# A change to a kernel

A Trainium2 kernel in raw Bass. Each change is traced through the code before it is run; then its result is given, and at the end why.

## The inputs

From the reference program:

~~~python
kernel_name = 'mk_recurrent_d1_jaxref_r8_073b31'
_drawn_inputs = setup_inputs
def setup_inputs(seed: int=0):
    np.random.seed(seed)
    _w = jnp.asarray
    def _L0_attn_setup():
        import jax, jax.numpy as jnp
        import numpy as np
        D_MODEL = 256
        NHEAD = 16
        LN_EPS = 1e-05
        key = jax.random.key(seed)
        ks = jax.random.split(key, 6)
        scale = 1.0 / np.sqrt(D_MODEL)
        return {'x': jax.random.normal(ks[0], (4, 512, D_MODEL), dtype=jnp.float32), 'Wq': jax.random.normal(ks[1], (D_MODEL, D_MODEL), dtype=jnp.float32) * scale, 'Wv': jax.random.normal(ks[2], (D_MODEL, D_MODEL), dtype=jnp.float32) * scale, 'Wg': jax.random.normal(ks[3], (D_MODEL, D_MODEL), dtype=jnp.float32) * scale, 'Wo': jax.random.normal(ks[4], (D_MODEL, D_MODEL), dtype=jnp.float32) * scale, 'beta': jnp.full((NHEAD,), -0.2, dtype=jnp.float32), 'ln_g': jnp.ones((D_MODEL,), dtype=jnp.float32), 'ln_b': jnp.zeros((D_MODEL,), dtype=jnp.float32)}
    _L0_attn_in = _L0_attn_setup()
    def _L0_ffn_setup():
        import jax, jax.numpy as jnp
        import numpy as np
        NUM_EXPERTS = 8
        TOP_K = 2
        key = jax.random.key(seed)
        ks = jax.random.split(key, 5)
        B, L, D, H = (2, 256, 256, 512)
        return {'layer_input': jax.random.normal(ks[0], (B, L, D), jnp.float32), 'router_weight': jax.random.normal(ks[1], (NUM_EXPERTS, D), jnp.float32) * 0.02, 'w_in': jax.random.normal(ks[2], (NUM_EXPERTS, 2 * H, D), jnp.float32) * 0.02, 'w_out': jax.random.normal(ks[3], (NUM_EXPERTS, D, H), jnp.float32) * 0.02, 'bias': jax.random.normal(ks[4], (D,), jnp.float32) * 0.02}
    _L0_ffn_in = _L0_ffn_setup()
    _d = {'L0_attn_x': _L0_attn_in['x'], 'L0_attn_Wq': _L0_attn_in['Wq'], 'L0_attn_Wv': _L0_attn_in['Wv'], 'L0_attn_Wg': _L0_attn_in['Wg'], 'L0_attn_Wo': _L0_attn_in['Wo'], 'L0_attn_beta': _L0_attn_in['beta'], 'L0_attn_ln_g': _L0_attn_in['ln_g'], 'L0_attn_ln_b': _L0_attn_in['ln_b'], 'L0_ffn_router_weight': _L0_ffn_in['router_weight'], 'L0_ffn_w_in': _L0_ffn_in['w_in'], 'L0_ffn_w_out': _L0_ffn_in['w_out'], 'L0_ffn_bias': _L0_ffn_in['bias']}
    _x0 = _d['L0_attn_x']
    _d['L0_attn_x'] = jax.random.normal(jax.random.fold_in(jax.random.key(seed), 1), (8, 512, 256), dtype=_x0.dtype)
    del _x0
    return _d
def setup_inputs(seed=0):
    import zlib
    import numpy as np
    out = dict(_drawn_inputs(seed))
    spreads = {'L0_attn_beta': (-0.20000000298023224, 0.6),
     'L0_attn_ln_g': (1.0, 0.6),
     'L0_attn_ln_b': (0.0, 0.8)}
    factors = {'L0_attn_Wq': 6.976,
     'L0_attn_Wv': 6.883,
     'L0_attn_Wg': 7.312,
     'L0_attn_Wo': 6.877,
     'L0_ffn_router_weight': 8.0,
     'L0_ffn_w_in': 8.0,
     'L0_ffn_w_out': 8.0,
     'L0_ffn_bias': 37.82}
    for name, (base, spread) in spreads.items():
        noise = np.random.default_rng([zlib.crc32(name.encode()), seed]).standard_normal(out[name].shape)
        drawn = base * np.exp(spread * noise) if base else spread * noise
        out[name] = jnp.asarray(drawn.astype(out[name].dtype))
    for name, factor in factors.items():
        out[name] = (out[name] * factor).astype(out[name].dtype)
    return out
~~~

## The kernel

This version passes the check below. Parts that the changes do not touch are left out, as marked.

~~~python
from contextlib import ExitStack
import numpy as np
import concourse.bass as bass
from concourse import mybir
F32, F16, I32 = mybir.dt.float32, mybir.dt.float16, mybir.dt.int32
ALU, ACT, AX = mybir.AluOpType, mybir.ActivationFunctionType, mybir.AxisListType
P = 128
B, S, D = 8, 512, 256
T = B * S
NT = T // P
KD = D // P
TPC = S // P
CH = B
NH = 16
E, HID, TOPK = 8, 512, 2
# ... lines 16 to 22 left out
ROW = D + META
EW = KD * 2 * HID + KH * D
EARLY = 6
CONVERT = 6
PIECES = 4
# ... lines 28 to 33 stand in the diff
WSCALE = 16.0
EPS = 1e-5
MASKED = -3.0e38
# ... lines 37 to 43 stand in the diff
    with eng.Fori(peeled, end - stride + 1, stride) as i:
        body(i)
def build(nc, x, wq, wv, wg, wo, beta, ln_g, ln_b, router, w_exp, bias, out):
    ctx = ExitStack()
    with ctx:
        def sb(name, shape, dt=F32):
            return ctx.enter_context(nc.sbuf_tensor(name, shape, dt))
# ... lines 51 to 54 left out
        w_raw = sb("w_raw", [P, E * EW])
        w_hi = w_raw[:, 0:E * EW // 2].bitcast(F16)
        w_lo = w_raw[:, E * EW // 2:E * EW].bitcast(F16)
        xst = w_raw[:, E * EW - NT * D:E * EW].rearrange("p (t d) -> p t d", d=D)
        rows_raw = sb("rows_raw", [P, NT * ROW])
        rows = rows_raw[:, :].rearrange("p (t r) -> p t r", r=ROW)
        xs_raw = sb("xs_raw", [P, NT * D])
        xnT = xs_raw[:, :].bitcast(F16).rearrange("p (c q n) -> p c q n", c=CH, q=2 * KD)
        s_all = xs_raw[:, :].rearrange("p (t d) -> p t d", d=D)
        WORK = 5 * KD * S + X_EARLY * TPC * D
        work = sb("work", [P, WORK])
# ... lines 66 to 75 left out
        x_early = work[:, at[0]:WORK].rearrange("p (t d) -> p t d", d=D)
# ... lines 77 to 95 left out
        y_in = [part(w_raw, TPC * TOPK * D).rearrange("p (t c d) -> p t c d", t=TPC, c=TOPK)
                for _ in range(CH)]
        x_late = part(w_raw, (CH - X_EARLY) * TPC * D).rearrange("p (t d) -> p t d", d=D)
        assert at[0] <= E * EW
        res = [a[:, :, 0, :] for a in y_in]
# ... lines 101 to 105 left out
        by_tile, by_expert = ((NT, E), "te"), ((GROUPS, E, GT), "get")
        e_of, lg_lo, lg, lg2, cand = [routing(*by_tile) for _ in range(5)]
        oh = [routing(*by_tile) for _ in range(TOPK)]
        run, slot_of = [routing(*by_expert) for _ in range(2)]
        seg = routing((E, GT), "et")
# ... lines 111 to 118 left out
        before = routing((P,), "k", dt=F16, words=P // 2)
# ... lines 120 to 123 left out
        wat_hi = sb("wat_hi", [P, 4, KD, D], F16)
        wat_lo = sb("wat_lo", [P, 4, KD, D], F16)
        rt_st = sb("rt_st", [P, KD, E])
        rt = sb("rt", [P, KD, 2, E], F16)
        ident32 = sb("ident32", [P, P])
        fill32 = sb("fill32", [P, ROW])
# ... lines 130 to 138 stand in the diff
        blk_row = sb("blk_row", [1, BLOCKS], I32)
        pos_i = [sb(f"pos_i{c}", [P, NT], I32) for c in range(TOPK)]
        bankA, bankB, bankC, bankD = [
            ctx.enter_context(nc.psum_tensor(f"bank{n}", [P, 2, 512], F32)) for n in "ABCD"]
        AB = [bankA, bankB]
# ... lines 144 to 147 left out
        x_loaded = [sem(f"x_loaded{i}") for i in range(2)]
# ... lines 149 to 151 left out
        consts, pool_step = sem("consts"), sem("pool_step")
# ... lines 153 to 155 left out
        bn_done, x_var, x_rstd, x_norm = map(sem, ("bn_done", "x_var", "x_rstd", "x_norm"))
        xt_ps, xt_hi_ready, xt_lo_ready = map(sem, ("xt_ps", "xt_hi_ready", "xt_lo_ready"))
        logits_done, lg_lo_ready, route_step, chosen_ready, ranks_done = map(
            sem, ("logits_done", "lg_lo_ready", "route_step", "chosen_ready", "ranks_done"))
# ... lines 160 to 168 left out
        w_hi_ready, w_lo_ready = sem("w_hi_ready"), sem("w_lo_ready")
        x_early_loaded, x_late_loaded = sem("x_early_loaded"), sem("x_late_loaded")
# ... lines 171 to 176 left out
        y_loaded = [sem(f"y_loaded{c}") for c in range(CH)]
        moe_sum, moe_silu, gated, res_ready, late_ready = map(
            sem, ("moe_sum", "moe_silu", "gated", "res_ready", "late_ready"))
        stored = sem("stored")
        x_v = x.rearrange("(t p) d -> p t d", p=P)
# ... lines 182 to 187 left out
        def _(sp):
            def load_x(g):
                for i in range(2):
                    if not isinstance(g, int) or g >= 2:
                        sp.wait_ge(x_loaded[i], g * 8)
                    sp.dma_start(xst[:, bass.ds(g * TPC + i * TPC, TPC), :],
                                 x_v[:, bass.ds(g * TPC + i * TPC, TPC), :]).then_inc(x_loaded[i], 16)
            repeat(sp, 2, CH, 2, load_x)
            def load_w(c):
                for i in range(PIECES):
                    if not isinstance(c, int) or i >= STAGES:
# ... lines 199 to 205 stand in the diff
            for e in range(E):
# ... lines 207 to 214 stand in the diff
                if not isinstance(b, int) or b >= 2:
                    sp.wait_ge(slot_t_ps, b - 1)
                    sp.wait_ge(meta_ready, b - 1)
                row = sp.value_load(blk_row[0:1, bass.ds(b, 1)], min_val=0, max_val=E * REGION // P)
                sp.dma_start(slot_in[i], slots_v[:, bass.ds(row, SB), :]).then_inc(slot_loaded[i], 16)
# ... lines 220 to 222 left out
            repeat(sp, 2, BLOCKS - 1, 2, two)
            load_slots(BLOCKS - 1, (BLOCKS - 1) % 2)
            sp.wait_ge(y_scattered[0], 16 * SB * ((BLOCKS + 1) // 2))
            sp.wait_ge(y_scattered[1], 16 * SB * (BLOCKS // 2))
            for c in range(CH):
                sp.dma_start(y_in[c], y_v[:, c * TPC:(c + 1) * TPC, :, :]).then_inc(y_loaded[c], 16)
# ... lines 229 to 238 stand in the diff
        def _(pool):
            n = [0]
            def step(ins):
                n[0] += 1
# ... lines 243 to 246 left out
            pool.nop().then_inc(consts, 1)
            pool.memset(neg_half[:, :], -0.5)
            pool.memset(spare[:, :], 0.0)
# ... lines 250 to 256 left out
            pool.nop().then_inc(consts, 1)
            def rstd(i, var_ready, count, out_ready):
                pool.wait_ge(var_ready, count)
                pool.tensor_scalar(stat[i][:, 2, :], mv[i][:, :, 0], -1.0, None, ALU.mult)
                step(pool.tensor_scalar(stat[i][:, 0, :], mv[i][:, :, 1], EPS, None, ALU.add))
# ... lines 262 to 269 stand in the diff
                      allow_small_or_imprecise_dtypes=True)
            pool.iota(blk_of[:, :], [[1, BLOCKS]], base=0, channel_multiplier=0,
                      allow_small_or_imprecise_dtypes=True)
            pool.iota(region[:, :], [[REGION, E]], base=0, channel_multiplier=0,
                      allow_small_or_imprecise_dtypes=True)
# ... lines 275 to 283 stand in the diff
                    bounds_check=SLOTS - 1, oob_is_err=False).then_inc(rows_scattered, 16)
            scatters = [(pos_i[k][:, t:t + 1], rows[:, t, :]) for t in range(NT) for k in range(TOPK)]
            def scatter(first, end):
                for a in range(first, end):
                    slot, row = scatters[a]
                    if a % (TOPK * GT) == 0:
                        pool.wait_ge(routed, a // (TOPK * GT) + 1)
                    pool.indirect_dma_start(
                        out=slots_dram, out_offset=bass.IndirectOffsetOnAxis(slot, 0), in_=row, in_offset=None,
                        bounds_check=SLOTS - 1, oob_is_err=False).then_inc(rows_scattered, 16)
            done = SCATTERS_FIRST
            scatter(0, done)
            for c in range(EARLY):
# ... lines 297 to 303 stand in the diff
            def meta(b, i, first):
                pool.wait_ge(slot_loaded[i], b * 8 + 16 if i == 0 else b * 8 + 8)
                if not first:
                    pool.wait_ge(y_sb, b - 1)
                    pool.wait_ge(y_scattered[i], b * 16 if i == 0 else b * 16 - 16)
                e_b = blk_e[:, bass.ds(b, 1)].to_broadcast([P, SB])
# ... lines 310 to 312 left out
                pool.tensor_tensor(spare[:, i:i + 1], spare[:, 6:7], spare[:, 6:7], ALU.add)
# ... lines 314 to 320 left out
                pool.tensor_tensor(gate_c[i][:, :], gate_c[i][:, :], slot_in[i][:, :, D + 2], ALU.add)
                pool.tensor_copy(dest[i][:, :], dest_f[i][:, :]).then_inc(meta_ready, 1)
            def scatter_y(b, i):
                pool.wait_ge(y_sb, b + 1)
                pool.wait_ge(meta_ready, b + 1)
                pool.tensor_tensor(spare[:, 2 + i:3 + i], spare[:, 6:7], spare[:, 6:7], ALU.add)
                for s in range(SB):
                    pool.indirect_dma_start(
                        out=y_dram, out_offset=bass.IndirectOffsetOnAxis(dest[i][:, s:s + 1], 0),
                        in_=ys[i][:, s, :], in_offset=None,
                        bounds_check=ROWS_OUT - 1, oob_is_err=False).then_inc(y_scattered[i], 16)
            pool.wait_ge(rows_scattered, 16 * N_SCATTERS)
# ... lines 333 to 335 left out
            with pool.Fori(2, BLOCKS - 2, 2) as b:
# ... lines 337 to 339 left out
                scatter_y(b, 0)
            meta(BLOCKS - 1, 0, False)
            scatter_y(BLOCKS - 2, 1)
            scatter_y(BLOCKS - 1, 0)
# ... lines 344 to 358 stand in the diff
            act.dma_start(rt_st[:, :, :], router).then_inc(rt_loaded, 16)
            for n, a in enumerate((wq, wv, wg, wo)):
                act.dma_start(wat_st[:, n, :, :], a.rearrange("(k p) d -> p k d", p=P))\
# ... lines 362 to 374 stand in the diff
                                          bias=stat[i][:, 2, j % TPC:j % TPC + 1],
                                          scale=stat[i][:, 1, j % TPC:j % TPC + 1])
                last.then_inc(x_norm, 1)
            def high_xt(g, i):
                act.wait_ge(xt_ps, g + 1)
                act.activation(xnT[:, g, 0:KD, :], AB[i][:, :, :], ACT.Copy).then_inc(xt_hi_ready, 1)
            def route(g):
                tiles = slice(g * GT, (g + 1) * GT)
                act.wait_ge(logits_done, (g + 1) * GC)
                act.activation(lg_lo[:, tiles, :], logits_ps[:, tiles, 1, :], ACT.Copy).then_inc(lg_lo_ready, 1)
            def route_gates(g):
# ... lines 386 to 394 stand in the diff
                if g == GC + 2:
                    route_gates(0)
            high_xt(CH - 1, 1)
            route(1)
            route_gates(1)
            def affine(c):
                act.wait_ge(zt_ps, c)
                if not isinstance(c, int) or c >= 2:
# ... lines 403 to 406 left out
            def split_p(c):
                if not isinstance(c, int) or c >= 2:
# ... lines 409 to 412 left out
            def convert_w(c, i):
                act.wait_ge(wst_loaded[i % STAGES], c * (PIECES // STAGES * 16) + (i // STAGES * 16 + 16))
                act.activation(w_hi[:, bass.ds((c * PIECES + i) * PIECE, PIECE)], wst[:, i % STAGES, :],
                               ACT.Copy, scale=WSCALE).then_inc(w_hi_ready, 1)
            def keep_s(c):
                act.wait_ge(o_ps, c)
# ... lines 419 to 425 stand in the diff
                    split_p(c)
                act.wait_ge(g_ps, c + 1)
                if later:
                    act.wait_ge(p_ready, KD * c)
# ... lines 430 to 435 stand in the diff
                for j in range(TPC):
                    last = act.activation(z[:, j, :], bankD[:, j // 2, j % 2 * D:j % 2 * D + D],
                                          ACT.Identity, bias=stat[0][:, 2, j:j + 1],
                                          scale=stat[0][:, 1, j:j + 1])
                last.then_inc(z_ready, 1)
                if later:
                    keep_s(c)
            repeat(act, 1, CONVERT, 1, recur)
            for c in range(CONVERT, EARLY):
                recur(c, convert=False)
# ... lines 446 to 450 left out
            def halves(b, i, first, last=False):
                for j in range(2):
# ... lines 453 to 457 left out
                    act.activation(sil[j], AB[j][:, :, 0:BLOCK], ACT.Silu,
                                   scale=1.0 / WSCALE).then_inc(sil_ready, 1)
                    act.wait_ge(g_ready, b * 2 + j + 1)
                    if first < 0:
                        act.wait_ge(y_ps, b - 1)
                    act.activation(g_hi[i][:, 2 * j:2 * j + 2, :], g32[j], ACT.Copy)\
# ... lines 464 to 469 stand in the diff
            act.activation(half_bias, half_bias, ACT.Copy, scale=0.5).then_inc(bias_halved, 1)
            halves(1, 1, 0)
            with act.Fori(2, BLOCKS - 2, 2) as b:
# ... lines 473 to 489 stand in the diff
        def _(dve):
            n = [0]
            def step(ins):
                n[0] += 1
                ins.then_inc(route_step, 1)
                dve.wait_ge(route_step, n[0])
            dve.wait_ge(rt_hi, 1)
            dve.scalar_tensor_tensor(rt[:, :, 1, :], rt_st[:, :, :], WSCALE, rt[:, :, 0, :],
                                     ALU.mult, ALU.subtract).then_inc(rt_split, 1)
# ... lines 499 to 517 stand in the diff
            def low_xt(g, i):
                dve.wait_ge(xt_hi_ready, g + 1)
# ... lines 520 to 527 stand in the diff
            def choose(g):
                tiles = slice(g * GT, (g + 1) * GT)
                def by_token(a):
                    return a[:, tiles].unsqueeze(2).to_broadcast([P, GT, E])
                lg_g, lg2_g, cand_g, e_g = lg[:, tiles, :], lg2[:, tiles, :], cand[:, tiles, :], e_of[:, tiles, :]
                dve.wait_ge(lg_lo_ready, g + 1)
                dve.wait_ge(consts, 3)
                step(dve.tensor_tensor(lg_g, logits_ps[:, tiles, 0, :], lg_lo[:, tiles, :], ALU.add))
                for c, src in enumerate((lg_g, lg2_g)):
                    step(dve.tensor_reduce(top[c][:, tiles], src, AX.X, ALU.max))
                    step(dve.tensor_tensor(cand_g, src, by_token(top[c]), ALU.is_equal))
                    step(dve.scalar_tensor_tensor(cand_g, cand_g, -16.0, e_g, ALU.mult, ALU.add))
                    step(dve.tensor_reduce(least[c][:, tiles], cand_g, AX.X, ALU.min))
                    step(dve.tensor_tensor(oh[c][:, tiles, :], cand_g, by_token(least[c]), ALU.is_equal))
                    if c == 0:
                        step(dve.scalar_tensor_tensor(lg2_g, oh[0][:, tiles, :], MASKED, lg_g,
                                                      ALU.mult, ALU.add))
                dve.tensor_tensor(chosen[:, g, :, :].rearrange("p e t -> p t e"), oh[0][:, tiles, :],
# ... lines 546 to 560 stand in the diff
                for c in range(TOPK):
                    step(dve.tensor_tensor(cand_g, oh[c][:, tiles, :], slot_g.rearrange("p e t -> p t e"),
                                           ALU.mult))
                    step(dve.tensor_reduce(pos[c][:, tiles], cand_g, AX.X, ALU.add))
                    dve.tensor_copy(pos_i[c][:, tiles], pos[c][:, tiles])
                dve.tensor_copy(rows[:, tiles, D], least[0][:, tiles])
                dve.tensor_copy(rows[:, tiles, D + 3], tok_row[:, tiles])
                dve.wait_ge(th_ready, g + 1)
                dve.tensor_scalar(rows[:, tiles, D + 1], th[:, tiles], 1.0 / WSCALE, None, ALU.mult)
                dve.tensor_scalar(rows[:, tiles, D + 2], th[:, tiles], -0.5 / WSCALE, 0.5 / WSCALE,
                                  ALU.mult, ALU.add).then_inc(routed, 1)
# ... lines 572 to 586 stand in the diff
                step(dve.tensor_single_scalar(n_blk_i[:, :], n_blk_i[:, :], BLOCK.bit_length() - 1,
                                              ALU.logical_shift_right))
                step(dve.tensor_copy(n_blk[:, :], n_blk_i[:, :]))
                step(dve.tensor_tensor_scan(blk_end[:, :], seg[:, 0, 1:E + 1], n_blk[:, :], 0.0,
                                            ALU.mult, ALU.add))
                by_block = [P, BLOCKS, E]
                step(dve.tensor_tensor(blk_le[:, :, :], blk_end[:, :].unsqueeze(1).to_broadcast(by_block),
                                       blk_of[:, :].unsqueeze(2).to_broadcast(by_block), ALU.is_le))
                dve.tensor_tensor(blk_n[:, :, :], blk_le[:, :, :], n_blk[:, :].unsqueeze(1).to_broadcast(by_block),
                                  ALU.mult)
                step(dve.tensor_reduce(blk_e8[:, :], blk_le[:, :, :], AX.X, ALU.add))
                step(dve.tensor_reduce(blk_s[:, :], blk_n[:, :, :], AX.X, ALU.add))
                step(dve.tensor_tensor(blk_row_f[:, :], blk_of[:, :], blk_s[:, :], ALU.subtract))
                step(dve.scalar_tensor_tensor(blk_row_f[:, :], blk_e8[:, :], float(REGION // BLOCK), blk_row_f[:, :],
                                              ALU.mult, ALU.add))
                dve.tensor_scalar(blk_row[:, :], blk_row_f[0:1, :], float(SB), float(E * REGION // P), ALU.mult, ALU.min)
                step(dve.tensor_single_scalar(blk_e8[:, :], blk_e8[:, :], float(E - 1), ALU.min))
                dve.tensor_single_scalar(blk_off[:, :], blk_e8[0:1, :], float(EW), ALU.mult)
                dve.tensor_single_scalar(blk_e[:, :], blk_e8[:, :], -16.0, ALU.add)
                dve.tensor_tensor(pad_row[:, :], region[0:1, :], n_e[0:1, :], ALU.add).then_inc(blocks_ready, 1)
            dve.wait_ge(lam_ready, 1)
            def recur(c, convert=True):
                later = not isinstance(c, int) or c >= 1
                dve.wait_ge(v_ps, c + 1)
                if later:
                    dve.wait_ge(yt_ps, c)
                for m in range(KD):
# ... lines 614 to 619 stand in the diff
                   .then_inc(prod_ready, 1)
# ... lines 621 to 627 stand in the diff
                else:
                    dve.wait_ge(x_var, CH)
                for j in range(TPC):
                    last = dve.bn_stats(bn[0][:, j, :], bankD[:, j // 2, j % 2 * D:j % 2 * D + D])
                last.then_inc(ybn_done, 1)
                dve.wait_ge(ybn_done, c + 1)
                if later:
                    dve.wait_ge(y_rstd, c)
                dve.memset(spare[:, 4:5], 0.0)
# ... lines 637 to 642 stand in the diff
                    dve.scalar_tensor_tensor(w_lo[:, piece], wst[:, i % STAGES, :], WSCALE, w_hi[:, piece],
                                             ALU.mult, ALU.subtract).then_inc(w_lo_ready, 1)
            def times_gate(c):
                for m in range(KD):
                    dve.wait_ge(w_ready, KD * (c - 1) + m + 1)
# ... lines 648 to 654 left out
            repeat(dve, 1, CONVERT, 1, recur)
            for c in range(CONVERT, EARLY):
                recur(c, convert=False)
            dve.wait_ge(rows_scattered, 16 * N_SCATTERS)
# ... lines 659 to 669 left out
            def gate_y(b, i, first):
# ... lines 671 to 674 left out
                for s in range(SB):
                    last = dve.scalar_tensor_tensor(ys[i][:, s, :], bankC[:, i, s * D:s * D + D],
                                                    gate_c[i][:, s:s + 1], half_bias,
                                                    ALU.mult, ALU.add)
# ... lines 679 to 689 left out
            with dve.Fori(2, BLOCKS - 2, 2) as b:
# ... lines 691 to 697 left out
            def sum_y(c):
                dve.wait_ge(y_loaded[c], 16)
                dve.tensor_tensor(res[c], y_in[c][:, :, 0, :], y_in[c][:, :, 1, :], ALU.add)\
                   .then_inc(moe_sum, 1)
            def finish(c):
                dve.wait_ge(moe_silu, c + 1)
# ... lines 704 to 723 stand in the diff
        @block.tensor
        def _(pe):
            def three(out_ap, pairs, hi_l, lo_l, hi_r, lo_r):
                todo = [(a(k), b(k)) for k in pairs for a, b in ((hi_l, hi_r), (hi_l, lo_r), (lo_l, hi_r))]
                for n, (lhsT, rhs) in enumerate(todo):
                    last = pe.matmul(out_ap, lhsT, rhs, start=(n == 0), stop=(n == len(todo) - 1))
                return last
            pe.wait_ge(consts, 2)
            def transpose_x(g, i):
                pe.wait_ge(x_norm, g + 1)
                if g >= 2:
                    pe.wait_ge(xt_lo_ready, g - 1)
                for j in range(TPC):
                    for k in range(KD):
                        last = pe.transpose(AB[i][:, k, j * P:j * P + P],
                                            rows[:, g * TPC + j, k * P:k * P + P], ident32[:, :])
                last.then_inc(xt_ps, 1)
            def route_x(g):
                pe.wait_ge(xt_lo_ready, g + 1)
                for j in range(TPC):
                    dst = logits_ps[:, g * TPC + j, :, :].rearrange("p h e -> p (h e)")
# ... lines 745 to 749 left out
            def count_ranks(g):
                pe.wait_ge(chosen_ready, g + 1)
                chosen_g = chosen[:, g, :, :].rearrange("p e t -> p (e t)")
                pe.matmul(rank_ps[:, g, :, :].rearrange("p e t -> p (e t)"), before[:, :], chosen_g,
                          start=True, stop=True)
                pe.matmul(total_ps[:, g, :, :].rearrange("p e t -> p (e t)"), ones16[:, :], chosen_g,
                          start=True, stop=True).then_inc(ranks_done, 1)
            transpose_x(0, 0)
            pe.wait_ge(rt_split, 1)
            for g in range(1, CH):
                transpose_x(g, g % 2)
                if g == GC + 1:
                    count_ranks(0)
                route_x(g - 1).then_inc(logits_done, 1)
            route_x(CH - 1).then_inc(logits_done, 1)
            def project(bank, a, c):
                for m in range(KD):
                    last = three(bank[:, m, :], range(KD),
                                 lambda k: wat_hi[:, a, k, m * P:m * P + P],
                                 lambda k: wat_lo[:, a, k, m * P:m * P + P],
                                 lambda k: xnT[:, bass.ds(c, 1), k, :].rearrange("p a n -> p (a n)"),
                                 lambda k: xnT[:, bass.ds(c, 1), KD + k, :].rearrange("p a n -> p (a n)"))
                return last
            def transpose_z(c, after_blocks=False):
# ... lines 774 to 776 left out
                for j in range(TPC):
# ... lines 778 to 781 left out
            def project_out(c):
                pe.wait_ge(p_lo_ready, KD * c)
                for j in range(TPC):
# ... lines 785 to 791 left out
            def recur(c, after_blocks=False):
                later = not isinstance(c, int) or c >= 1
                if after_blocks:
                    pe.wait_ge(g_ready, 2 * BLOCKS)
                    pe.wait_ge(y_sb, BLOCKS)
# ... lines 797 to 809 stand in the diff
                pe.wait_ge(prod_ready, c + 1)
                if later:
                    pe.wait_ge(w_ready, KD * c)
                for j in range(TPC):
                    for m in range(KD):
                        last = pe.transpose(bankD[:, j // 2, j % 2 * D + m * P:j % 2 * D + m * P + P],
                                            states[:, m, j * P:j * P + P], ident32[:, :])
                last.then_inc(yt_ps, 1)
                if later:
                    pe.wait_ge(gate_ready, c + 1)
                    project_out(c)
            repeat(pe, 1, EARLY, 1, recur)
            def weights_at(b):
                return pe.value_load(blk_off[0:1, bass.ds(b, 1)], min_val=0, max_val=(E - 1) * EW)
# ... lines 824 to 832 left out
            def hidden(b, i, j, off, first):
                if not first:
                    pe.wait_ge(g_ready, b * 2 - 1 + j)
                for m in (2 * j, 2 * j + 1):
                    for half in range(2):
                        col = half * HID + m * P
                        last = three(AB[j][:, m % 2, half * BLOCK:half * BLOCK + BLOCK], range(KD),
                                     lambda k: w_hi[:, bass.ds(off + (k * 2 * HID + col), P)],
                                     lambda k: w_lo[:, bass.ds(off + (k * 2 * HID + col), P)],
# ... lines 842 to 844 left out
            def outputs(b, i, off, first):
# ... lines 846 to 848 left out
                for s in range(SB):
                    last = three(bankC[:, i, s * D:s * D + D], range(KH),
                                 lambda k: g_hi[i][:, k, s * P:s * P + P],
                                 lambda k: g_lo[i][:, k, s * P:s * P + P],
                                 lambda k: w_hi[:, bass.ds(off + (KD * 2 * HID + k * D), D)],
                                 lambda k: w_lo[:, bass.ds(off + (KD * 2 * HID + k * D), D)])
# ... lines 855 to 864 left out
            pe.wait_ge(w_lo_ready, CONVERT * PIECES)
            pe.wait_ge(z_ready, EARLY)
            pe.wait_ge(s_ready, EARLY - 1)
# ... lines 868 to 870 left out
            with pe.Fori(2, BLOCKS - 2, 2) as b:
# ... lines 872 to 875 left out
            recur(EARLY, True)
            for c in range(EARLY + 1, CH):
                recur(c)
            transpose_z(CH)
            project_out(CH)
_OUT_SHAPE = (B, S, D)
def kernel(L0_attn_x, L0_attn_Wq, L0_attn_Wv, L0_attn_Wg, L0_attn_Wo, L0_attn_beta, L0_attn_ln_g,
# ... lines 883 to 892 left out
    arrays = {
# ... lines 894 to 896 left out
        "beta": column(np.repeat(np.asarray(L0_attn_beta), D // NH)),
# ... lines 898 to 910 left out
~~~

## The check

Each version is built for the chip and then run in the instruction-level simulator with its race detector on. The run must end, and the outputs must be finite and agree with the reference within bounds. A version can fail by a data race, a semaphore race, a deadlock, NaN or inf, wrong values, a read of memory that it has not written, or a refusal by the build. The simulator fills memory that was never written with NaN and refuses most reads of bytes that still belong to an earlier tile.

## Change 1, to the kernel above

~~~diff
--- before.py
+++ after.py
@@ -28,6 +28,8 @@
 PIECE = E * EW // (CONVERT * PIECES)
 STAGES = 4
 X_EARLY = 4
+AHEAD = 4
+X_POOL = 6
 GROUPS = 2
 GT = NT // GROUPS
 GC = CH // GROUPS
@@ -37,7 +39,8 @@
 ROWS_OUT = TOPK * T
 NO_ROW = float(ROWS_OUT + 1)
 N_SCATTERS = TOPK * NT
-SCATTERS_FIRST = 22
+SCATTERS_FIRST = 18
+SCATTERS_EACH = 11
 def repeat(eng, peeled, end, stride, body):
     for i in range(0, peeled, stride):
         body(i)
@@ -130,9 +133,9 @@
         cols = sb("cols", [P, 4, KD])
         neg_half = sb("neg_half", [P, TPC])
         spare = sb("spare", [P, 7])
-        bn = [sb(f"bn{i}", [P, TPC, 6]) for i in range(2)]
-        mv = [sb(f"mv{i}", [P, TPC, 2]) for i in range(2)]
-        stat = [sb(f"stat{i}", [P, 3, TPC]) for i in range(2)]
+        bn = [sb(f"bn{i}", [P, TPC, 6]) for i in range(AHEAD)]
+        mv = [sb(f"mv{i}", [P, TPC, 2]) for i in range(AHEAD)]
+        stat = [sb(f"stat{i}", [P, 3, TPC]) for i in range(AHEAD)]
         pad_row = sb("pad_row", [1, E], I32)
         blk_e = sb("blk_e", [P, BLOCKS])
         blk_off = sb("blk_off", [1, BLOCKS], I32)
@@ -199,7 +202,7 @@
                         sp.wait_ge(w_lo_ready, c * PIECES + (i + 1 - STAGES))
                     sp.dma_start(wst[:, i % STAGES, :], w_exp_v[:, bass.ds(c * PIECES + i, 1), :].rearrange(
                         "p a w -> p (a w)")).then_inc(wst_loaded[i % STAGES], 16)
-            repeat(sp, 1, CONVERT, 1, load_w)
+            load_w(0)
             sp.wait_ge(blocks_ready, 1)
             no_tokens = fill32[:, :].unsqueeze(1).to_broadcast([P, SB, ROW])
             sp.dma_start(slots_v[:, E * REGION // P:, :], no_tokens).then_inc(pads_filled, 16)
@@ -207,8 +210,8 @@
                 row = sp.value_load(pad_row[0:1, e:e + 1], min_val=0, max_val=SLOTS - BLOCK)
                 sp.dma_start(slots_dram[bass.ds(row, BLOCK), :].rearrange("(s p) r -> p s r", p=P),
                              no_tokens).then_inc(pads_filled, 16)
-            sp.wait_ge(w_lo_ready, CONVERT * PIECES)
-            sp.dma_start(x_early, x_v[:, 0:X_EARLY * TPC, :]).then_inc(x_early_loaded, 16)
+            with sp.Fori(1, CONVERT) as c:
+                load_w(c)
             sp.wait_ge(pads_filled, 16 * (E + 1))
             sp.wait_ge(rows_scattered, 16 * N_SCATTERS)
             def load_slots(b, i):
@@ -229,10 +232,10 @@
                 if c == X_EARLY - 1:
                     sp.dma_start(x_late, x_v[:, X_EARLY * TPC:, :]).then_inc(x_late_loaded, 16)
             for c in range(CH):
-                if c < X_EARLY:
+                if c < X_POOL:
                     sp.wait_ge(res_ready, c + 1)
                 else:
-                    sp.wait_ge(late_ready, c + 1 - X_EARLY)
+                    sp.wait_ge(late_ready, c + 1 - X_POOL)
                 sp.dma_start(out_v[:, c * TPC:(c + 1) * TPC, :], res[c]).then_inc(stored, 16)
             sp.wait_ge(stored, 16 * CH)
         @block.gpsimd
@@ -262,8 +265,8 @@
                 step(pool.tensor_tensor(stat[i][:, 1, :], stat[i][:, 0, :], neg_half[:, :], ALU.pow))
                 pool.tensor_tensor(stat[i][:, 2, :], stat[i][:, 2, :], stat[i][:, 1, :],
                                    ALU.mult).then_inc(out_ready, 1)
-            rstd(0, x_var, 1, x_rstd)
-            rstd(1, x_var, 2, x_rstd)
+            for g in range(AHEAD - 1):
+                rstd(g, x_var, g + 1, x_rstd)
             pool.iota(e_of[:, :, :], [[0, NT], [1, E]], base=0, channel_multiplier=0,
                       allow_small_or_imprecise_dtypes=True)
             pool.iota(tok_row[:, :], [[2 * P, NT]], base=1, channel_multiplier=2,
@@ -275,9 +278,10 @@
             step(pool.memset(seg[:, :, :], 1.0))
             step(pool.memset(seg[:, :, 0:1], 0.0))
             pool.nop().then_inc(consts, 1)
-            for g in range(2, CH):
-                pool.wait_ge(x_norm, g - 1)
-                rstd(g % 2, x_var, g + 1, x_rstd)
+            for g in range(AHEAD - 1, CH):
+                if g >= AHEAD:
+                    pool.wait_ge(x_norm, g + 1 - AHEAD)
+                rstd(g % AHEAD, x_var, g + 1, x_rstd)
             def scatter(slot, row):
                 pool.indirect_dma_start(
                     out=slots_dram, out_offset=bass.IndirectOffsetOnAxis(slot, 0), in_=row, in_offset=None,
@@ -297,7 +301,7 @@
                 if c >= 1:
                     pool.wait_ge(z_ready, c)
                 rstd(0, y_var, c + 1, y_rstd)
-                end = SCATTERS_FIRST + (N_SCATTERS - SCATTERS_FIRST) * (c + 1) // EARLY
+                end = min(done + SCATTERS_EACH, N_SCATTERS)
                 scatter(done, end)
                 done = end
             n_meta = n[0]
@@ -344,15 +348,18 @@
             n[0] += 3 * BLOCKS
             pool.wait_ge(x_early_loaded, 16)
             def add_x(c):
+                if c == X_EARLY:
+                    pool.wait_ge(x_late_loaded, 16)
+                x_c = (x_early[:, c * TPC:(c + 1) * TPC, :] if c < X_EARLY else
+                       x_late[:, (c - X_EARLY) * TPC:(c - X_EARLY + 1) * TPC, :])
                 pool.wait_ge(gated, c + 1)
-                pool.tensor_tensor(res[c], res[c], x_early[:, c * TPC:(c + 1) * TPC, :], ALU.add)\
-                    .then_inc(res_ready, 1)
+                pool.tensor_tensor(res[c], res[c], x_c, ALU.add).then_inc(res_ready, 1)
             for c in range(EARLY, CH):
                 pool.wait_ge(z_ready, c)
                 rstd(0, y_var, c + 1, y_rstd)
                 if c == EARLY:
                     add_x(0)
-            for c in range(1, X_EARLY):
+            for c in range(1, X_POOL):
                 add_x(c)
         @block.scalar
         def _(act):
@@ -362,13 +369,16 @@
                    .then_inc(wat_loaded, 16)
             for n, a in enumerate((beta, ln_g, ln_b)):
                 act.dma_start(cols[:, n, :], a).then_inc(cols_loaded, 16)
+            act.wait_ge(consts, 2)
+            act.activation(spare[:, 3:4], spare[:, 2:3], ACT.Silu)
             act.wait_ge(rt_loaded, 16)
             act.activation(rt[:, :, 0, :], rt_st[:, :, :], ACT.Copy, scale=WSCALE).then_inc(rt_hi, 1)
             act.wait_ge(cols_loaded, 48)
             act.activation(cols[:, 3, :], cols[:, 0, :], ACT.Tanh, scale=0.5).then_inc(lam_th, 1)
             act.wait_ge(wat_loaded, 64)
             act.activation(wat_hi[:, :, :, :], wat_st, ACT.Copy, scale=WSCALE).then_inc(wat_hi_ready, 1)
-            def norm_x(g, i):
+            def norm_x(g):
+                i = g % AHEAD
                 act.wait_ge(x_rstd, g + 1)
                 for j in range(g * TPC, (g + 1) * TPC):
                     last = act.activation(rows[:, j, 0:D], xst[:, j, :], ACT.Identity,
@@ -386,9 +396,9 @@
                 tiles = slice(g * GT, (g + 1) * GT)
                 act.wait_ge(tops_ready, g + 1)
                 act.activation(th[:, tiles], th[:, tiles], ACT.Tanh, scale=0.5 / WSCALE).then_inc(th_ready, 1)
-            norm_x(0, 0)
+            norm_x(0)
             for g in range(1, CH):
-                norm_x(g, g % 2)
+                norm_x(g)
                 high_xt(g - 1, 1 - g % 2)
                 if g == GC + 1:
                     route(0)
@@ -419,7 +429,11 @@
                 act.activation(s_all[:, bass.ds(c * TPC - TPC, TPC), :].rearrange("p t d -> p (t d)"),
                                bankC[:, :, :].rearrange("p a b -> p (a b)"), ACT.Copy,
                                scale=1.0 / WSCALE).then_inc(s_ready, 1)
-            def recur(c, convert=True):
+            def silu_moe(*chunks):
+                for c in chunks:
+                    act.wait_ge(moe_sum, c + 1)
+                    act.activation(res[c], res[c], ACT.Silu).then_inc(moe_silu, 1)
+            def recur(c, convert=True, between=()):
                 later = not isinstance(c, int) or c >= 1
                 if later:
                     affine(c)
@@ -430,6 +444,7 @@
                 act.activation(gate, bankC[:, :, :], ACT.Silu, scale=1.0 / WSCALE).then_inc(gate_ready, 1)
                 for i in range(PIECES if convert else 0):
                     convert_w(c, i)
+                silu_moe(*between)
                 act.wait_ge(y_rstd, c + 1)
                 if later:
                     act.wait_ge(zt_ps, c)
@@ -464,6 +479,8 @@
                        .then_inc(g_hi_ready, 1)
             act.wait_ge(rows_scattered, 16 * N_SCATTERS)
             act.dma_start(half_bias, bias).then_inc(bias_loaded, 16)
+            act.wait_ge(w_lo_ready, CONVERT * PIECES)
+            act.dma_start(x_early, x_v[:, 0:X_EARLY * TPC, :]).then_inc(x_early_loaded, 16)
             high_slots(0, 0, True)
             halves(0, 0, 1)
             act.wait_ge(bias_loaded, 16)
@@ -473,17 +490,12 @@
                 halves(b, 0, -1)
                 halves(b + 1, 1, -1)
             halves(BLOCKS - 1, 0, -1, True)
-            def silu_moe(*chunks):
-                for c in chunks:
-                    act.wait_ge(moe_sum, c + 1)
-                    act.activation(res[c], res[c], ACT.Silu).then_inc(moe_silu, 1)
             recur(6, False)
             silu_moe(0, 1)
-            recur(7, False)
-            silu_moe(2)
+            recur(7, False, between=(2, 3))
             affine(CH)
             split_p(CH)
-            silu_moe(3, 4, 5, 6)
+            silu_moe(4, 5, 6)
             keep_s(CH)
             silu_moe(7)
         @block.vector
@@ -499,19 +511,17 @@
             dve.wait_ge(lam_th, 1)
             dve.tensor_scalar(cols[:, 3, :], cols[:, 3, :], 0.5, 0.5, ALU.mult, ALU.add)\
                .then_inc(lam_ready, 1)
-            def stats_x(g, i):
-                dve.wait_ge(x_loaded[i], (g * 8 + 16) if i == 0 else (g * 8 + 8))
-                later = not isinstance(g, int) or g >= 2
-                if later:
-                    dve.wait_ge(x_var, g - 1)
+            def stats_x(g):
+                i = g % AHEAD
+                dve.wait_ge(x_loaded[g % 2], g // 2 * 16 + 16)
+                if g >= AHEAD:
+                    dve.wait_ge(x_var, g + 1 - AHEAD)
                 for j in range(TPC):
-                    last = dve.bn_stats(bn[i][:, j, :],
-                                        xst[:, bass.ds(g * TPC + j, 1), :].rearrange("p a d -> p (a d)"))
+                    last = dve.bn_stats(bn[i][:, j, :], xst[:, g * TPC + j, :])
                 last.then_inc(bn_done, 1)
                 dve.wait_ge(bn_done, g + 1)
-                if later:
-                    dve.wait_ge(x_rstd, g - 1)
-                dve.memset(spare[:, 4 + i:5 + i], 0.0)
+                if g >= AHEAD:
+                    dve.wait_ge(x_rstd, g + 1 - AHEAD)
                 for j in range(TPC):
                     last = dve.bn_aggr(mv[i][:, j, :], bn[i][:, j, :])
                 last.then_inc(x_var, 1)
@@ -520,8 +530,8 @@
                 dve.tensor_tensor(xnT[:, g, KD:2 * KD, :], AB[i][:, :, :], xnT[:, g, 0:KD, :],
                                   ALU.subtract).then_inc(xt_lo_ready, 1)
             dve.wait_ge(consts, 2)
-            stats_x(0, 0)
-            stats_x(1, 1)
+            for g in range(AHEAD - 1):
+                stats_x(g)
             dve.wait_ge(wat_hi_ready, 1)
             dve.scalar_tensor_tensor(wat_lo[:, :, :, :], wat_st, WSCALE, wat_hi[:, :, :, :],
                                      ALU.mult, ALU.subtract).then_inc(wat_lo_ready, 1)
@@ -546,15 +556,17 @@
                                   oh[1][:, tiles, :], ALU.add).then_inc(chosen_ready, 1)
                 dve.tensor_tensor(th[:, tiles], top[0][:, tiles], top[1][:, tiles], ALU.subtract)\
                    .then_inc(tops_ready, 1)
-            def place(g):
-                tiles = slice(g * GT, (g + 1) * GT)
-                run_g, slot_g, cand_g = run[:, g, :, :], slot_of[:, g, :, :], cand[:, tiles, :]
+            def count(g):
+                run_g, slot_g = run[:, g, :, :], slot_of[:, g, :, :]
                 flat = "p e t -> p (e t)"
                 dve.wait_ge(ranks_done, g + 1)
                 step(dve.tensor_tensor_scan(run_g.rearrange(flat), seg[:, :, :].rearrange(flat),
                                             total_ps[:, g, :, :].rearrange(flat), 0.0, ALU.mult, ALU.add))
                 step(dve.tensor_tensor(slot_g, run_g, total_ps[:, g, :, :], ALU.subtract))
                 step(dve.tensor_tensor(slot_g, slot_g, rank_ps[:, g, :, :], ALU.add))
+            def place(g):
+                tiles = slice(g * GT, (g + 1) * GT)
+                slot_g, cand_g = slot_of[:, g, :, :], cand[:, tiles, :]
                 start = region if g == 0 else base
                 step(dve.tensor_tensor(slot_g, slot_g, start[:, :].unsqueeze(2).to_broadcast([P, E, GT]),
                                        ALU.add))
@@ -572,15 +584,15 @@
                 if g == 0:
                     step(dve.tensor_tensor(base[:, :], region[:, :], run[:, 0, :, GT - 1], ALU.add))
             for g in range(CH):
-                if g + 2 < CH:
-                    stats_x(g + 2, g % 2)
+                if g + AHEAD - 1 < CH:
+                    stats_x(g + AHEAD - 1)
                 low_xt(g, g % 2)
                 if g == GC:
                     choose(0)
                 if g == GC + 1:
+                    count(0)
                     place(0)
             choose(1)
-            place(1)
             def list_blocks():
                 step(dve.tensor_tensor(n_e[:, :], run[:, 0, :, GT - 1], run[:, 1, :, GT - 1], ALU.add))
                 step(dve.tensor_scalar(n_blk_i[:, :], n_e[:, :], float(BLOCK - 1), None, ALU.add))
@@ -614,6 +626,8 @@
                     last = dve.tensor_tensor_scan(states[:, m, :], cols[:, 3, m:m + 1].to_broadcast([P, S]),
                                                   bankA[:, m, :], 0.0, ALU.mult, ALU.add)
                 last.then_inc(states_ready, 1)
+                if not later:
+                    count(1)
                 dve.wait_ge(q_ps, c + 1)
                 dve.wait_ge(states_ready, c + 1)
                 dve.scalar_tensor_tensor(states, bankB[:, :, :], 1.0 / WSCALE ** 2, states, ALU.mult, ALU.mult)\
@@ -621,7 +635,7 @@
                 if later:
                     times_gate(c)
                 else:
-                    list_blocks()
+                    place(1)
                 dve.wait_ge(yt_ps, c + 1)
                 if later:
                     dve.wait_ge(y_var, c)
@@ -637,6 +651,8 @@
                 for j in range(TPC):
                     last = dve.bn_aggr(mv[0][:, j, :], bn[0][:, j, :])
                 last.then_inc(y_var, 1)
+                if not later:
+                    list_blocks()
                 for i in range(PIECES if convert else 0):
                     dve.wait_ge(w_hi_ready, c * PIECES + (i + 1))
                     piece = bass.ds((c * PIECES + i) * PIECE, PIECE)
@@ -704,20 +720,21 @@
                 dve.wait_ge(s_ready, c + 1)
                 dve.tensor_tensor(res[c], res[c], s_all[:, c * TPC:(c + 1) * TPC, :], ALU.mult)\
                    .then_inc(gated, 1)
-                if c >= X_EARLY:
+                if c >= X_POOL:
                     dve.wait_ge(gated, c + 1)
                     dve.wait_ge(x_late_loaded, 16)
                     dve.tensor_tensor(res[c], res[c], x_late[:, (c - X_EARLY) * TPC:(c - X_EARLY + 1) * TPC, :],
                                       ALU.add).then_inc(late_ready, 1)
             recur(6, False)
-            sum_y(0)
-            sum_y(1)
+            for c in range(4):
+                sum_y(c)
             finish(0)
             recur(7, False)
-            sum_y(2)
-            finish(1)
+            for c in range(1, 4):
+                finish(c)
+            sum_y(4)
             times_gate(CH)
-            for c in range(3, CH):
+            for c in range(5, CH):
                 sum_y(c)
                 finish(c - 1)
             finish(CH - 1)
@@ -797,13 +814,13 @@
                 elif later:
                     pe.wait_ge(states_ready, c)
                 project(bankA, 1, c).then_inc(v_ps, 1)
+                if not later:
+                    count_ranks(1)
                 if later:
                     pe.wait_ge(prod_ready, c)
                 project(bankB, 0, c).then_inc(q_ps, 1)
                 if later:
                     transpose_z(c, after_blocks)
-                else:
-                    count_ranks(1)
                 if not isinstance(c, int) or c >= 2:
                     pe.wait_ge(s_ready, c - 1)
                 project(bankC, 2, c).then_inc(g_ps, 1)
~~~

### Trace

**1. Hunks in order.**
- AHEAD=4, X_POOL=6; SCATTERS_FIRST 18, SCATTERS_EACH 11.
- `bn`, `mv`, `stat` go from two copies to four.
- SP: `load_w(0)`, then pads, then `load_w(1..5)`; the wait on `w_lo_ready` and the `x_early` load leave SP.
- SP stores: six chunks wait `res_ready`, two wait `late_ready`.
- Pool: three early `rstd`, the rest on a ring of four; new scatter ends; `add_x` up to chunk 5.
- ACT: a Silu on `spare`; `norm_x` on the ring; `x_early` load; `silu_moe` inside `recur(7)`.
- DVE: `stats_x` on the ring, its `spare` memset gone; `place` split into `count` and `place`; `place(1)` and `list_blocks` moved; tail reordered.
- PE: `count_ranks(1)` moves between the bankA and bankB projections.

**2. Space.** Growth is 2*(24+8+12)*4 = 352 B per partition. Visible large tensors: w_raw 98304, rows_raw 33280 (META 4, from indices D..D+3), xs_raw 32768, work 36864, wat_hi and wat_lo 8192: 209408. Then rt_st 64, rt 64, ident32 512, fill32 1040: 211088. Small ones: cols 32, neg_half 16, spare 28, bn/mv/stat now 704, pad_row 32, three block lists near 156 each with 39 blocks, pos_i 256: about 212624. Against about 212,800 this leaves about 200 B. Omitted declarations could use it; the total cannot be closed, so a small risk of a refusal remains.

**3. Statistics ring.** For g=4, DVE waits `x_var` >= 1, so `bn_aggr` of group 0 has read `bn[0]`, and `x_rstd` >= 1, so Pool has read `mv[0]`. For g=7 both are 4: group 3 is finished. Pool's `rstd(4)` waits `x_norm` >= 1 and `rstd(7)` waits 4: ACT has read that `stat` slot. Load thresholds `g // 2 * 16 + 16`: g=0,1 give 16, g=2,3 give 32, g=7 gives 64, each matching all DMAs of its semaphore so far. The removed memset wrote `spare` columns 4 and 5, which no printed line reads; `dve.wait_ge(bn_done, g + 1)` still orders bn_stats before bn_aggr.

**4. Does the deeper ring deadlock?** DVE's `low_xt(4)` follows `stats_x(7)`, needing `x_rstd` 4. Pool's fourth, `rstd(3)`, has no `x_norm` wait and needs only `x_var` 4, already reached at g=0. At g=5 `place(0)` needs `th_ready` 1: ACT passes `norm_x(6)` (statistics from DVE g=3) and `high_xt(5)`, whose PE transpose needs `xt_lo_ready` 4 from `low_xt(3)`. No cycle.

**5. Reuse of slot 0 in recur.** DVE waits `x_var` CH before `bn[0]`. For `mv[0]` and `stat[0]`, `yt_ps` 1 follows PE work on all groups, hence all `x_norm` and `x_rstd`; `rstd(0, y_var, 1, ...)` follows that too.

**6. ACT's Silu on spare.** It reads column 2, writes column 3. Is column 2 written? `pool.memset(spare[:, :], 0.0)` precedes the nop for `consts`; the lines between are omitted, yet DVE's previous `spare` memset relied on the same `consts` 2. Pool writes columns 2 and 3 again in `scatter_y`, behind `y_sb`, which depends on later ACT outputs. The operands are SBUF and finite.

**7. count, place and PSUM.** PE: `count_ranks(1)` waits `chosen_ready` 2, raised after `choose(1)` read its logits. DVE's `count(1)` waits `ranks_done` 2 and reads `total_ps` and `rank_ps` before raising `prod_ready` 1. PE's first-chunk transposes write bankD only after `pe.wait_ge(prod_ready, c + 1)`. Should the rank tensors lie in bankD, that wait protects them; in bankC the earlier order would have had no protection either. Their placement is omitted. `place(1)` touches SBUF only. PE's project into bankB follows the last `xt_lo_ready`, so no reader is left.

**8. Does moving place(1) and list_blocks clobber routing buffers?** Their storage is omitted. `place(1)` previously had no order against ACT's `gate` or `convert_w(0, i)` either, and `y_var` 1 still follows it. `list_blocks` now follows `y_var`, so `z` of chunk 0 and ACT's second trip may overlap it. A `w_hi` overlap by `convert_w(1, i)` is shut out: its load is issued after SP's `sp.wait_ge(blocks_ready, 1)`. An overlap with `states` or `z` would be a fault, but no printed line places routing in `work`. This stays the main unknown.

**9. SP order.** `load_w(0)` fills four stages without a wait. `blocks_ready` needs neither `load_w(1)` nor w_lo of chunk 0, as `list_blocks` stands before the conversion. Then c=1, i=0 waits `w_lo_ready` 1; c=5, i=3 waits 20. No cycle. `load_slots` loses the `w_lo_ready` 24 wait; `rows_scattered` remains. `slot_in`'s storage is omitted; it cannot share bytes with the live `x_early` of the old order.

**10. x_early on ACT.** ACT waits `w_lo_ready` 24, raised by DVE in recur(5), which needs only ACT work already behind it. Any `wst` bytes there are consumed. Pool waits `x_early_loaded` 16.

**11. Scatters.** Ends are 18, 29, 40, 51, 62, 64, 64. Entry 32 falls in c=1 and waits `routed` 2, raised by `place(1)` before `y_var` 1. The last trip issues none; the total is 64.

**12. Tail.** DVE sums chunks 0–3, `finish(0)`, then recur(7). ACT's `between=(2, 3)` needs `moe_sum` 4, already raised, before `y_rstd` 8. `finish(1..3)` needs `moe_silu` 4. Pool's `add_x(0)` needs `gated` 1, raised before recur(7). After `sum_y(4)`, `times_gate(CH)` lets ACT pass `split_p(CH)`; `finish(4)` needs `moe_silu` 5, for which `moe_sum` 5 exists. `finish(7)` needs `keep_s(CH)`, which waits only for PE's last output, and silu 7, for which all sums exist. Pool adds 0–5 (`x_late` parts 0 and 1 after `x_late_loaded`), DVE 6 and 7; SP waits `late_ready` 1 and 2. Counts match.

**13. Weighing.** No printed line shows a race, cycle or wrong value. The riskiest change is the later `list_blocks`; for weights it is closed by `sp.wait_ge(blocks_ready, 1)`, while possible aliasing and the narrow space remain unseen. The forecast is a pass.

Verdict before the run: it passes the check (chance of passing: 77 in 100).

### Result

The version passed the check.

## Why change 1 passed

A near version failed with a data race:

~~~text
PsumBankConflict: PSUM bank conflict (core 0): PE WRITE(bankD) and the earlier DVE READ(bankD) both use PSUM bank 7, partitions 0-31, and nothing orders them: the earlier instruction is DVE instruction #122 and engine PE is only synchronized with DVE instructions through #121.
[cut]
~~~

From that version to this one:

~~~diff
--- before.py
+++ after.py
@@ -557,7 +557,6 @@
                 dve.tensor_tensor(th[:, tiles], top[0][:, tiles], top[1][:, tiles], ALU.subtract)\
                    .then_inc(tops_ready, 1)
-            def place(g):
-                tiles = slice(g * GT, (g + 1) * GT)
-                run_g, slot_g, cand_g = run[:, g, :, :], slot_of[:, g, :, :], cand[:, tiles, :]
+            def count(g):
+                run_g, slot_g = run[:, g, :, :], slot_of[:, g, :, :]
                 flat = "p e t -> p (e t)"
                 dve.wait_ge(ranks_done, g + 1)
@@ -566,4 +565,7 @@
                 step(dve.tensor_tensor(slot_g, run_g, total_ps[:, g, :, :], ALU.subtract))
                 step(dve.tensor_tensor(slot_g, slot_g, rank_ps[:, g, :, :], ALU.add))
+            def place(g):
+                tiles = slice(g * GT, (g + 1) * GT)
+                slot_g, cand_g = slot_of[:, g, :, :], cand[:, tiles, :]
                 start = region if g == 0 else base
                 step(dve.tensor_tensor(slot_g, slot_g, start[:, :].unsqueeze(2).to_broadcast([P, E, GT]),
@@ -589,4 +591,5 @@
                     choose(0)
                 if g == GC + 1:
+                    count(0)
                     place(0)
             choose(1)
@@ -624,4 +627,6 @@
                                                   bankA[:, m, :], 0.0, ALU.mult, ALU.add)
                 last.then_inc(states_ready, 1)
+                if not later:
+                    count(1)
                 dve.wait_ge(q_ps, c + 1)
                 dve.wait_ge(states_ready, c + 1)
@@ -810,4 +815,6 @@
                     pe.wait_ge(states_ready, c)
                 project(bankA, 1, c).then_inc(v_ps, 1)
+                if not later:
+                    count_ranks(1)
                 if later:
                     pe.wait_ge(prod_ready, c)
@@ -815,6 +822,4 @@
                 if later:
                     transpose_z(c, after_blocks)
-                else:
-                    count_ranks(1)
                 if not isinstance(c, int) or c >= 2:
                     pe.wait_ge(s_ready, c - 1)
~~~

The easiest place to break is the move of `place(1)` behind the increment of `prod_ready`, because ranking reads PSUM. The code decides it. PE's first-chunk transposes write bankD after only `pe.wait_ge(prod_ready, c + 1)`, so every DVE read of rank data in that bank must finish before DVE raises `prod_ready`.

Here `count(1)`, which holds all reads of `total_ps` and `rank_ps`, stands after `states_ready` and before the product. Each read goes through `step`, which waits on `route_step`, so all have completed. What remains in `place(1)` reads SBUF. `count_ranks(1)` was moved ahead of the bankB projection, so `count(1)` gets `ranks_done` 2 earlier.

The near version kept the PSUM reads inside `place`. Its message has PE writing bankD while ordered with DVE only through #121, and DVE #122 reading bankD. Likely #121 is the product that increments `prod_ready`, and #122 the first scan over `total_ps`; the message names neither. In the kernel before the change, `place(1)` ran whole before DVE's `recur`, so the same wait covered it.

The Trainium skill's PSUM page says a TensorE write and a VectorE read of one bank and quadrant at once raise an error and can return wrong data. The near version on a chip is not run.

The trace in hindsight. Step 7 decided it: it placed the `count(1)` reads before `prod_ready` and tied PE's bankD write to `pe.wait_ge(prod_ready, c + 1)`. Step 13 nevertheless ranked the later `list_blocks` as the riskiest change, while the near run failed at the hazard step 7 had closed.

Step 7 left the bank of the rank tensors open because the lines are omitted; the message makes bankD likely. Step 2's total used a guessed 39 blocks, and steps 6, 8 and 9 rested partly on omitted lines. The pass settles that the tensors fit in the build and that the checker found no race through the hidden aliases of step 8. It settles nothing about a chip.

To carry over. When work is moved past a semaphore increment, list the PSUM reads inside it and check whether another engine's next write to that bank waits on that very increment; split off the reads and keep them ahead of it.
